# A change to a kernel

A Trainium2 kernel in raw Bass. Each change is traced through the code before it is run; then its result is given, and at the end why.

## The inputs

From the reference program:

~~~python
kernel_name = 'mk_gnn_preln_d2_gnn_r8_0325d6'
~~~

The reference program's inputs, by name, type and shape:

~~~text
x: float32 [6250, 256]
src: int32 [100000]
dst: int32 [100000]
edge_type_2: int32 [100000]
edge_weight: float32 [100000]
L0_gnn_gat_W: float32 [256, 256]
L0_gnn_att_src: float32 [4, 64]
L0_gnn_att_dst: float32 [4, 64]
L0_gnn_gat_bias: float32 [256]
L0_gnn_prelu1_a: float32 [256]
L0_gnn_Wq: float32 [256, 256]
L0_gnn_bq: float32 [256]
L0_gnn_Wk: float32 [256, 256]
L0_gnn_bk: float32 [256]
L0_gnn_Wv: float32 [256, 256]
L0_gnn_bv: float32 [256]
L0_gnn_Wskip: float32 [256, 256]
L0_gnn_bskip: float32 [256]
L0_gnn_prelu2_a: float32 [256]
L1_gnn_W_src: float32 [256, 256]
L1_gnn_W_dst: float32 [256, 256]
L1_gnn_att_src: float32 [2, 8, 32]
L1_gnn_att_dst: float32 [2, 8, 32]
L1_gnn_bias: float32 [256]
L1_gnn_ln1_g: float32 [256]
L1_gnn_ln1_b: float32 [256]
L1_gnn_ln2_g: float32 [256]
L1_gnn_ln2_b: float32 [256]
L1_gnn_ffn_W1: float32 [1024, 256]
L1_gnn_ffn_b1: float32 [1024]
L1_gnn_ffn_W2: float32 [256, 1024]
L1_gnn_ffn_b2: float32 [256]
~~~

## The kernel

This version passes the check below. Parts that the changes do not touch are left out, as marked.

~~~python
import concourse.bass as bass
from concourse import mybir
from contextlib import ExitStack
F32 = mybir.dt.float32
I32 = mybir.dt.int32
BF16 = mybir.dt.bfloat16
ALU = mybir.AluOpType
ACT = mybir.ActivationFunctionType
DVE_ENGINE = mybir.EngineType.DVE
PE_ENGINE = mybir.EngineType.PE
ACT_ENGINE = mybir.EngineType.Activation
P = 128
# ... lines 13 to 77 left out
def constants(nc, m):
    with ExitStack() as ctx:
        S = Sems(nc, ctx, "const")
        block = ctx.enter_context(nc.Block())
        @block.gpsimd
        def _(pool):
            nc.gpsimd.iota(m.iota[:, :], [[1, P]], base=0, channel_multiplier=0,
                           allow_small_or_imprecise_dtypes=True).then_inc(S["iota"], 1)
            nc.gpsimd.iota(m.pcol[:, :], [[0, 1]], base=0, channel_multiplier=1,
                           allow_small_or_imprecise_dtypes=True).then_inc(S["iota"], 1)
            nc.gpsimd.iota(m.ints[:, :], [[-G, HB]], base=0, channel_multiplier=1).then_inc(S["iota"], 1)
        @block.vector
        def _(dve):
# ... lines 91 to 97 left out
            dve.wait_ge(S["iota"], 3)
            nc.vector.tensor_scalar(m.first_row[:, :], m.ints[:, :], 0, None, ALU.is_equal)
            c.step(nc.vector.tensor_scalar(m.ident[:, :], m.iota[:, :], m.pcol[:, 0:1], None, ALU.is_equal))
# ... lines 101 to 112 left out
        self.tails = 0 if self.dot else width - D
        self.tab = m.tab_of(keys)
DOT_AHEAD = 25
VISIT_END = NBATCH * G
LEAD = 2 * G
TB = 5
HOT = 6
EXPAND_AT = (0, 0, 0, 0, 2, 4, 6, 7, 8, 10, 11, 12, 14, 15, 16, 16, 16)
def edge_pass(nc, m, dram, ph):
    H, R, X, Y, K, T = ph.H, ph.R, ph.X, ph.Y, ph.keys, ph.tails
    RQ = max(R, 32)
    ps = m.psum
    groups = RING // QUARTER
    SB = 3 if ph.typed else 4
    sum_banks = (0, 1, 2, 7) if ph.dot else range(SB)
    exp_banks = (3, 4, 5)
    per_bank = G if not ph.typed else G // 2
    def sum_ps(v):
        return ps[:, sum_banks[v % SB], 0:ph.WS]
    def expanded_at(g):
        return ps[:, 4 + g // per_bank, (g % per_bank) * 3 * K:(g % per_bank + 1) * 3 * K]
    weight_bank = 5 if ph.name == "gat" else 3
    raw_weights = ps[:, weight_bank, 0:R].rearrange("p (g h) -> p g h", g=G)
    row_weights = ps[:, weight_bank, P:P + R].rearrange("p (g h) -> p g h", g=G) if ph.typed else raw_weights
    shrink = m.shrink[:, 0:H] if ph.dot else ps[:, weight_bank, 2 * P:2 * P + H]
    logit_ps = ps[0:R, 6, 0:P]
    max_ps = ps[:, 6, P:P + R]
    grow_ps = ps[:, 6, 2 * P:2 * P + H]
    shifted, raw = m.shifted[:, 0:R], m.raw[:, 0:R]
    def logit(k):
        return m.logit[:, k % 2 * G:(k % 2 + 1) * G] if ph.dot else m.logit[:, 0:R]
    def by_visit(ap):
        return ap.rearrange("p (h g) -> p g h", h=H)
    def column(k, a):
        return m.tables[:, k % TB, a * G:(a + 1) * G]
    def onehot_at(v):
        return m.onehots[:, v % 4, :] if ph.dot else m.onehots[:, v % 8, :]
    hot = 2 if ph.dot else HOT
    def onehot_t(k):
        if ph.dot or k % HOT >= 4:
            return m.onehot_t[:, k % 2, :]
        return m.hot_ring.bitcast(BF16)[:, k % HOT, :]
    turned_onehots = ps[:, 7, 0:4 * P]
    def scaled_at(k):
        return Y[:, k % 2 * G:(k % 2 + 1) * G, :]
    def tails_at(k):
        return m.tails[:, k % 2, :, 0:T]
    def tile_at(slot, width):
        return X[:, bass.ds(slot, 1), 0:width].rearrange("p a w -> p (a w)")
    def slots_of(engine, v, n):
        at = v // G * RECORD + v % G
        return nc.values_load_multi_w_load_instructions(
            m.index[32:33, at:at + n], engines=[engine], min_val=0, max_val=RING - 1,
            skip_runtime_bounds_check_because="a tile's place in the ring is its number modulo the ring")[1]
    def need_of(engine, v):
        at = v // G * RECORD + G + v % G // QUARTER
        return nc.values_load_multi_w_load_instructions(m.index[32:33, at:at + 1], engines=[engine], min_val=1, max_val=NT)[1]
    def needs_of(engine, k):
        at = k * RECORD + G
        return nc.values_load_multi_w_load_instructions(m.index[32:33, at:at + 4], engines=[engine], min_val=1, max_val=NT)[1]
    with ExitStack() as ctx:
        S = Sems(nc, ctx, ph.name)
        block = ctx.enter_context(nc.Block())
        def batch_at(v):
            k, g = (v + G) // G, v % G
            return k if 0 <= k < NBATCH else None, g
        @block.sync
        def _(sp):
            for q in range(NTQ):
                f = q - LAG
                last = None
                if 0 <= f < NTQ - groups:
                    last = sp.value_load(m.index[64:65, f:f + 1], min_val=1, max_val=VISIT_END)
                sp.wait_ge(S[f"rows{q % groups}"], 16 * (q // groups * QUARTER + min(QUARTER, NT - q * QUARTER)))
                sp.sem_inc(S["arrived"], QUARTER)
                if last is not None:
                    sp.wait_ge(S["summed" if ph.dot else "scaled"], last)
                    sp.sem_inc(S["freed"], 1)
        @block.gpsimd
        def _(pool):
# ... lines 193 to 200 stand in the diff
                if k >= TB:
                    if ph.dot:
                        act.wait_ge(S["distance"], (k + 1 - TB) * G)
                    else:
                        act.wait_ge(S["scaled"], (k + 1 - TB) * G)
                act.dma_start(m.tables[:, k % TB, :], dram.tables[k // (P // G), :, k % (P // G), :]).then_inc(S[f"tables{k % TB}"], 16)
            def load_onehots(k):
                if k >= hot:
                    if ph.dot:
                        act.wait_ge(S["expanded"], (k - 1) * G)
                    else:
                        act.wait_ge(S["onehots_turned"], (k + 1 - HOT) * 4)
                act.dma_start(onehot_t(k), dram.onehot_t[k, :, :]).then_inc(S[f"onehot_t{k % hot}"], 16)
            def load_positions(k):
                if k >= 2:
                    act.wait_ge(S["onehot_t"], k - 1)
                act.dma_start(m.rel_row.bitcast(BF16)[:, k % 2, :], dram.rel16[k * G * P:(k + 1) * G * P].rearrange("(a n) -> a n", a=1).to_broadcast([P, G * P])).then_inc(S[f"positions{k % 2}"], 16)
            def store_onehots(k):
                act.wait_ge(S["onehot_t"], k + 1)
                act.dma_start(dram.onehot_t[k, :, :], onehot_t(k)).then_inc(S[f"onehot_stored{k % HOT}"], 16)
            def load_segments(k):
                if k >= 2:
                    act.wait_ge(S["maxes"], k - 1)
                act.dma_start(m.seg[0:R, k % 2, :], dram.segs[k * G:(k + 1) * G, :].unsqueeze(0).to_broadcast([H, G, SEG])).then_inc(S[f"segments{k % 2}"], 16)
                act.dma_start(m.joins[0:RQ:32, k % 2, :], dram.joins[k:k + 1, :, :, :].rearrange("k a t g -> k (a t g)").to_broadcast([RQ // 32, 4 * 2 * G])).then_inc(S[f"joins{k % 2}"], 16)
            def transfers(v):
                for first_at, transfer in {"gat": [(9 - 5 * G, load_positions), (9 - 3 * G, store_onehots), (-2 * G, load_segments), (4 - 2 * G, load_tables)],
                                           "attn": [(9 - 3 * G, load_onehots), (-2 * G, load_segments), (4 - 2 * G, load_tables)],
                                           "typed": [(8 - 4 * G, load_onehots), (-2 * G, load_segments), (4 - 2 * G, load_tables)]}[ph.name]:
                    k, g = divmod(v - first_at, G)
                    if g == 0 and 0 <= k < NBATCH:
                        transfer(k)
            def copy_tails(v):
                k, g = divmod(v, G)
                if g == 0 and k >= 2:
                    act.wait_ge(S["with_high"], k - 1)
                if g % QUARTER == 0:
                    act.wait_ge(S["arrived"], needs[g // QUARTER])
                nc.scalar.activation(tails_at(k)[:, g, :], X[:, bass.ds(slots[g], 1), D:D + T].rearrange("p a w -> p (a w)"), ACT.Copy).then_inc(S["tails"], 1)
            def weigh(k):
                act.wait_ge(S["shifted"], k + 1)
                if k:
                    act.wait_ge(S["rescaled"], k)
                    if not ph.dot:
                        act.wait_ge(S["scaled"], k * G)
                nc.scalar.activation(shrink, grow_ps, ACT.Exp, scale=m.first_hot[:, k:k + 1]).then_inc(S["shrink"], 1)
                if ph.dot:
                    nc.scalar.activation(m.weight[:, k % 2, 0:G], shifted, ACT.Exp).then_inc(S["weights"], 1)
                    act.wait_ge(S["weights"], k + 1)
                    nc.scalar.activation(m.neg_weight[:, k % 2, 0:G], m.weight[:, k % 2, 0:G], ACT.Copy, scale=-1.0).then_inc(S["neg"], 1)
                    act.wait_ge(S["neg"], k + 1)
                else:
                    nc.scalar.activation(raw_weights, by_visit(shifted), ACT.Exp).then_inc(S["weights"], 1)
                    nc.scalar.activation(scaled_at(k)[:, :, D:D + H], by_visit(shifted), ACT.Exp).then_inc(S["denominators"], 1)
            def distance(v):
                k, g = divmod(v, G)
                if g == 0:
                    act.wait_ge(S[f"tables{k % TB}"], (k // TB + 1) * 16)
                if v >= SB + 1:
                    act.wait_ge(S["added"], v - SB)
                nc.scalar.activation(m.dist[:, v % 4, :], m.iota[:, :], ACT.Abs, scale=-1.0,
                                     bias=column(k, 0)[:, g:g + 1]).then_inc(S["distance"], 1)
            def onehot(v):
                k, g = divmod(v, G)
                act.wait_ge(S["distance"], v + 1)
                if v == VISIT_END - 1:
                    act.wait_ge(S["added"], v - 3)
                nc.scalar.activation(m.onehots[:, v % 4, :], m.dist[:, v % 4, :], ACT.Relu,
                                     scale=m.neg_weight[:, k % 2, g:g + 1], bias=m.weight[:, k % 2, g:g + 1]).then_inc(S["onehot"], 1)
            def spacing(k):
                act.wait_ge(S[f"positions{k % 2}"], (k // 2 + 1) * 16)
                at = m.rel_row.bitcast(BF16)[:, k % 2, :]
                nc.scalar.activation(at, at, ACT.Abs, scale=-1.0, bias=m.pcol[:, 0:1]).then_inc(S["spacing"], 1)
            def transposed_onehot(k):
                act.wait_ge(S["spacing"], k + 1)
                if k >= HOT:
                    act.wait_ge(S["onehots_turned"], (k + 1 - HOT) * 4)
                    act.wait_ge(S[f"onehot_stored{k % HOT}"], k // HOT * 16)
                nc.scalar.activation(onehot_t(k), m.rel_row.bitcast(BF16)[:, k % 2, :], ACT.Relu, scale=-1.0, bias=m.ones[:, 0:1]).then_inc(S["onehot_t"], 1)
            def copy_onehots(j):
# ... lines 281 to 634 left out
def layernorm_stats(nc, dve, S, x, st, b, idle, tag="ln"):
# ... lines 636 to 640 left out
def inverse_root(nc, pool, S, m, st, b, tag="ln"):
    use(pool, S[tag + "_var"], b)
    nc.gpsimd.tensor_tensor(st[:, 9:10], st[:, 8:9], m.half[:, :], ALU.pow).then_inc(S[tag + "_rstd"], 1)
def visits_and_nodes_in(nc, m, args, dram):
# ... lines 645 to 647 left out
    before = [v_.take(NV // 2).bitcast(BF16) for _ in range(2)]
# ... lines 649 to 678 left out
    with ExitStack() as ctx:
        S = Sems(nc, ctx, "first")
# ... lines 681 to 743 left out
        def _(pool):
# ... lines 745 to 752 left out
            nc.gpsimd.iota(v_idx, [[P, VC]], base=0, channel_multiplier=1,
                           allow_small_or_imprecise_dtypes=True).then_inc(S["iota"], 1)
            nc.gpsimd.iota(v_row, [[1, NV]], base=0, channel_multiplier=0,
                           allow_small_or_imprecise_dtypes=True).then_inc(S["iota"], 1)
            nc.gpsimd.iota(m.head_int[:, 0:2 * H0], [[P, 2], [-64, H0]], base=0, channel_multiplier=1).then_inc(S["iota"], 1)
# ... lines 758 to 893 left out
        def _(dve):
# ... lines 895 to 921 left out
            dve.wait_ge(S["iota"], 3)
# ... lines 923 to 931 left out
                nc.vector.tensor_scalar(before[c % 2], v_row, v_end[:, c:c + 1], None, ALU.is_gt).then_inc(S["before"], 1)
# ... lines 933 to 1030 left out
def exponentials(nc, act, S, t, blocks=slice(0, NB), group=0):
# ... lines 1032 to 1034 left out
def head_shares(nc, m, dve, S, H, src_at, dst_at, eps, t, keep, own, meanwhile=None, blocks=slice(0, NB), group=0):
# ... lines 1036 to 1080 left out
        S = Sems(nc, ctx, "mid")
# ... lines 1082 to 1211 left out
def nodes_between(nc, m, args, dram, sp_):
# ... lines 1213 to 1224 left out
    with ExitStack() as ctx:
        S = Sems(nc, ctx, "between")
# ... lines 1227 to 1245 left out
        def _(pool):
            nc.gpsimd.iota(m.head_int[:, 0:2 * H2], [[P, 2], [-32, H2]], base=0, channel_multiplier=1).then_inc(S["iota"], 1)
# ... lines 1248 to 1340 left out
        def _(dve):
# ... lines 1342 to 1387 left out
            dve.wait_ge(S["iota"], 1)
# ... lines 1389 to 1409 left out
        S = Sems(nc, ctx, "ffn")
# ... lines 1411 to 1542 left out
                nc.vector.tensor_tensor(z[:, p % 2, :], z[:, p % 2, :], rows["ln1_g"], ALU.mult).then_inc(S["zg"], 1)
                use(dve, S["zg"], b)
                use(dve, S["turned"], b, U)
                use(dve, S["v_sum"], b, U)
                nc.vector.tensor_tensor(u[:, p, :], z[:, p % 2, :], rows["ln1_b"], ALU.add).then_inc(S["u"], 1)
            def residual(b, p):
                use(dve, S["down"], b)
                use(dve, S["vn"], b, 2)
                if first(b):
                    dve.wait_ge(S["b2"], 16)
                nc.vector.tensor_tensor(v[:, p % 2, :], ps[:, 6 + p % 2, 0:D], rows["b2"], ALU.add).then_inc(S["v"], 1)
                use(dve, S["v"], b)
                nc.vector.tensor_tensor(v[:, p % 2, :], v[:, p % 2, :], u[:, p, :], ALU.add).then_inc(S["v_sum"], 1)
                use(dve, S["v_sum"], b)
                layernorm_stats(nc, dve, S, v[:, p % 2, :], st2[:, p, :], b, idle, "l2")
            def output(b, p):
                use(dve, S["l2_rstd"], b)
                vacated(dve, S[f"out_stored{p}"], b, p)
                nc.vector.tensor_scalar(o[:, p, :], v[:, p % 2, :], st2[:, p, 6:7], st2[:, p, 9:10], ALU.subtract, ALU.mult).then_inc(S["vn"], 1)
            head_shares(nc, m, dve, S, H2, 0, 2 * H2, 0.0, t, keep, own, None, groups[0])
            dve.wait_ge(S["keep_share"], 1)
            node_blocks(dve, (7, output), (2, normalize), (5, residual), (0, attention))
class Held:
    pass
def build_program(nc, x, edges, weights, src_by_edge, gat_W, att_src0, att_dst0, gat_bias, prelu1, Wq_t, bq, Wk_t, Wv, bv, Wskip, bskip, prelu2,
                  W_src, W_src_t, W_dst, att_src1, att_dst1, bias1, ln1_g, ln1_b, ln2_g, ln2_b, W1_t, b1, W2_t, b2, out):
    args = Held()
    (args.x, args.gat_W, args.att_src0, args.att_dst0, args.gat_bias, args.prelu1) = (x, gat_W, att_src0, att_dst0, gat_bias, prelu1)
    (args.Wq_t, args.bq, args.Wk_t, args.Wv, args.bv, args.Wskip, args.bskip, args.prelu2) = (Wq_t, bq, Wk_t, Wv, bv, Wskip, bskip, prelu2)
    (args.W_src, args.W_src_t, args.W_dst, args.att_src1, args.att_dst1, args.bias1) = (W_src, W_src_t, W_dst, att_src1, att_dst1, bias1)
    (args.ln1_g, args.ln1_b, args.ln2_g, args.ln2_b, args.W1_t, args.b1, args.W2_t, args.b2, args.out) = (ln1_g, ln1_b, ln2_g, ln2_b, W1_t, b1, W2_t, b2, out)
    m, dram = Held(), Held()
    dram.edges, dram.weights, args.src_by_edge = edges, weights, src_by_edge
    with ExitStack() as ctx:
        def sb(name, shape, dt=F32):
            return ctx.enter_context(nc.sbuf_tensor(name, shape, dt))
        def dr(name, shape, dt=F32):
            return nc.dram_tensor(name, shape, dt, kind="Internal").ap()
        dram.rel16 = dr("visit_positions", [NV * P], BF16)
        dram.onehot_t = dr("onehots", [NBATCH, P, G * P], BF16)
        dram.scal = dr("visit_scalars", [3, NV])
        dram.tables = dr("edge_tables", [VC, P, P // G, A * G])
        dram.by_column = dr("visit_places", [4 * NV], I32)
        dram.by_quarter = dr("quarter_places", [NV], I32)
        dram.segs = dr("visit_segments", [NV, SEG])
        dram.joins = dr("visit_joins", [NV // G, 4, 2, G])
        dram.t0 = dr("table_gat", [NP, T0])
        dram.t1 = dr("table_attn", [NP, W1])
        dram.t2 = dr("table_typed", [NP, T2])
        dram.skip = dr("skip_rows", [NP, D])
        dram.x2 = dr("x_after_layer0", [NP, D])
        dram.h1 = dr("h_layer1", [NP, D])
        m.big = sb("big", [P, BIGW])
        m.arena = m.big[:, 0:ARENA]
        m.acc = sb("acc", [P, NB * WA])
        m.index, m.src = sb("index", [P, NBATCH * RECORD], I32), sb("src_by_edge", [P, NT + 1], I32)
        kept = Space(m.big[:, :], RING * T2 + YR * WA)
        small_tab = kept.take(NB * 3 * H2)
        m.rel_row = kept.take(2, G * P // 2)
        m.self_logit = kept.take(NB, 4 * H2)
        m.hot_ring = Space(m.big[:, :], kept.at).take(HOT - 2, G * P // 2)
        def tab_of(keys):
            whole = m.big[:, ARENA:BIGW] if keys == WQ else small_tab
            return whole.bitcast(BF16)[:, 0:NB * 3 * keys].rearrange("p (b s k) -> p b s k", b=NB, s=3)
        m.tab_of = tab_of
        m.iota, m.pcol, m.ident = sb("iota", [P, P]), sb("pcol", [P, 1]), sb("ident", [P, P])
        m.ident16 = sb("ident16", [P, P], BF16)
        m.half, m.ones = sb("half", [P, 1]), sb("ones", [P, P])
        m.ints, m.head_int = sb("ints", [P, HB], I32), sb("head_int", [P, 2 * HB], I32)
        m.first_row = sb("first_row", [P, HB])
        m.first_hot, m.cont = sb("first_hot", [P, NBATCH]), sb("cont", [P, NBATCH])
        m.tables, m.seg, m.joins = sb("tables", [P, TB, A * G]), sb("seg", [P, 2, SEG]), sb("joins", [P, 2, 4 * 2 * G])
        m.onehot_t = sb("onehot_t", [P, 2, G * P], BF16)
        m.onehots = sb("onehots_or_distances", [P, 8, P])
        m.dist = m.onehots[:, 4:8, :]
        m.raw, m.logit, m.shifted = sb("raw", [P, P]), sb("logit", [P, P]), sb("shifted", [P, P])
        m.ahead, m.local, m.with_first, m.seg_max = sb("ahead", [P, P]), sb("local", [P, P]), sb("with_first", [P, P]), sb("seg_max", [P, P])
        m.ends, m.ends_t = sb("ends", [P, 64]), sb("ends_t", [P, 64])
        m.runs, m.outer = sb("runs", [P, 68]), sb("outer", [P, 64])
        m.joined, m.joined_t = sb("joined", [P, 96]), sb("joined_t", [P, 2, 96])
# ... lines 1623 to 1628 stand in the diff
        m.psum = ctx.enter_context(nc.psum_tensor("psum", [P, 8, 512], F32))
        constants(nc, m)
        visits_and_nodes_in(nc, m, args, dram)
        edge_pass(nc, m, dram, Phase(m, "gat", H0, dram.t0, T0, W0, H0))
        nodes_mid(nc, m, args, dram, Space(m.arena))
        edge_pass(nc, m, dram, Phase(m, "attn", 1, dram.t1, W1, WQ, WQ))
        nodes_between(nc, m, args, dram, Space(m.arena))
        edge_pass(nc, m, dram, Phase(m, "typed", H2, dram.t2, T2, WA, 2 * H2))
        nodes_ffn(nc, m, args, dram, Space(m.arena))
_INS = ["x", "edges", "weights", "src_by_edge", "L0_gnn_gat_W", "L0_gnn_att_src", "L0_gnn_att_dst", "L0_gnn_gat_bias", "L0_gnn_prelu1_a",
        "Wq_by_output", "L0_gnn_bq", "Wk_by_output", "L0_gnn_Wv", "L0_gnn_bv", "L0_gnn_Wskip", "L0_gnn_bskip",
        "L0_gnn_prelu2_a", "L1_gnn_W_src", "W_src_by_input", "L1_gnn_W_dst", "L1_gnn_att_src", "L1_gnn_att_dst", "L1_gnn_bias", "L1_gnn_ln1_g",
        "L1_gnn_ln1_b", "L1_gnn_ln2_g", "L1_gnn_ln2_b", "ffn_W1_by_input", "L1_gnn_ffn_b1", "ffn_W2_by_input", "L1_gnn_ffn_b2"]
def kernel(**inputs):
    import numpy as _np
    import concourse.bacc as _bacc
    from concourse import mybir as _mybir
    from concourse.bass_utils import run_bass_kernel_spmd as _run
    def tiled(a, fill):
        return _np.concatenate([a, _np.full((NT + 1) * P - a.shape[0], fill, a.dtype)]).reshape(NT + 1, P)
    given = {k: _np.ascontiguousarray(v) for k, v in inputs.items()}
    dst = given["dst"]
    given["edges"] = _np.stack([tiled(dst, PAD_NODE), tiled(dst[1:], PAD_NODE),
                                tiled(given["edge_type_2"], 0)], axis=1).reshape(NT + 1, 3 * P)
    given["src_by_edge"] = tiled(given["src"], 0).T
    given["weights"] = tiled(given["edge_weight"], 0)
    given["Wq_by_output"] = given["L0_gnn_Wq"].T
    wk, bk = given["L0_gnn_Wk"], given["L0_gnn_bk"]
    given["Wk_by_output"] = _np.concatenate([wk.T, bk[:, None]], axis=1)
    given["W_src_by_input"] = given["L1_gnn_W_src"].T
    given["ffn_W1_by_input"] = given["L1_gnn_ffn_W1"].T
    given["ffn_W2_by_input"] = given["L1_gnn_ffn_W2"].T
    given["x"] = _np.concatenate([given["x"], _np.zeros((NP - N, D), given["x"].dtype)])
    nc = _bacc.Bacc("TRN2", target_bir_lowering=False, num_devices=1)
    arrays, args = {}, []
    for name in _INS:
        a = _np.ascontiguousarray(given[name])
        arrays[f"in_{name}_dram"] = a
        args.append(nc.dram_tensor(f"in_{name}_dram", a.shape, _mybir.dt.from_np(a.dtype), kind="ExternalInput").ap())
    args.append(nc.dram_tensor("out_0_dram", (NP, D), _mybir.dt.float32, kind="ExternalOutput").ap())
    build_program(nc, *args)
    r = _run(nc, [arrays], core_ids=[0])
    return r.results[0]["out_0_dram"][:N]
~~~

## The check

Each version is built for the chip and then run in the instruction-level simulator with its race detector on. The run must end, and the outputs must be finite and agree with the reference within bounds. A version can fail by a data race, a semaphore race, a deadlock, NaN or inf, wrong values, a read of memory that it has not written, or a refusal by the build. The simulator fills memory that was never written with NaN and refuses most reads of bytes that still belong to an earlier tile.

## Change 1, to the kernel above

~~~diff
--- before.py
+++ after.py
@@ -193,8 +193,11 @@
             for t in range(NT):
                 if t >= RING and t % QUARTER == 0:
                     pool.wait_ge(S["freed"], t // QUARTER - groups + 1)
+                if t:
+                    pool.wait_ge(S["paused"], t)
                 pool.indirect_dma_start(X[:, t % RING, :], None, ph.table,
                                         bass.IndirectOffsetOnAxis(ap=m.src[:, t:t + 1], axis=0)).then_inc(S[f"rows{t // QUARTER % groups}"], 16)
+                nc.gpsimd.iota(m.pause[:, :], [[1, P]], base=0, channel_multiplier=0, allow_small_or_imprecise_dtypes=True).then_inc(S["paused"], 1)
         @block.scalar
         def _(act):
             def load_tables(k):
@@ -1623,6 +1626,7 @@
         m.grown, m.growth, m.shrink = sb("grown", [P, 1]), sb("growth", [P, HB]), sb("shrink", [P, HB])
         m.weight, m.neg_weight = sb("weight", [P, 2, G]), sb("neg_weight", [P, 2, G])
         scratch = sb("dot_products", [P, 3 * WQ])
+        m.pause = sb("pause", [P, P])
         m.junk = scratch[:, :].rearrange("p (a w) -> p a w", a=3)
         m.tails = scratch[:, 0:2 * G * TAIL].rearrange("p (k g t) -> p k g t", k=2, g=G)
         m.both = scratch[:, 2 * G * TAIL:2 * G * TAIL + G * 2 * HB].rearrange("p (g h) -> p g h", g=G)
~~~

### Trace

1. The diff, hunk by hunk.
 - Hunk 1, `edge_pass`, the `block.gpsimd` loop: adds `pool.wait_ge(S["paused"], t)` for t > 0 ahead of each gather. After the gather it adds `nc.gpsimd.iota(m.pause[:, :], ...)` incrementing `S["paused"]` by 1. The gather, its ring slot `t % RING`, and its `rows` semaphore keep their text.
 - Hunk 2, `build_program`: adds `m.pause = sb("pause", [P, P])`, F32, 512 bytes per partition. It stands after `scratch` and before the views of it.

2. Count for `paused`, first trips.
 - t=0: no wait on it, gather into slot 0, then iota 0 raises `paused` to 1 on completion.
 - t=1: the wait needs 1, which iota 0 gives; gather, then iota 1 gives 2.
 - t=2: the wait needs 2.
 - In general t iotas stand before trip t's wait and each adds 1, so the value asked for is exactly the number already issued. At t = NT-1 the wait needs NT-1 and NT-1 iotas are ahead of it. The last iota takes the value to NT with no waiter.
 - Every increment is by 1 on a compute instruction, and no DMA adds to this semaphore. A wait cannot be met early by another source: with t issued, value t means all of them are complete.

3. Could this wait join a cycle? An iota has no input and waits on nothing except its queue position. Ahead of it in trip t are `freed` and `paused`.
 - At t = RING the first `freed` wait needs RING // QUARTER - groups + 1. Since groups = RING // QUARTER, that is 1.
 - The sync engine gives it after `arrived` and `last`, which depend on gathers of earlier tiles. Those were issued before the `freed` wait, and their own gates were iotas 0 to RING-1.
 - No iota depends on a consumer, and no consumer reads `paused`. At the last quarter the same holds, because gathers still leave in order of t. The dependency graph gains only Pool-to-Pool edges pointing backwards in time, so no cycle forms.

4. Do two iotas collide on `m.pause`? All write the same 128 partitions by 128 columns. The Trainium skill's GPSIMD page says consecutive Pool instructions are not a barrier between the Q7 cores, and that a wait on the producer's completion semaphore orders them. Iota t comes after `wait_ge(S["paused"], t)`, which covers iota t-1 and everything before. The write-after-write within a pass is therefore ordered.

5. What about pass to pass? The last iota of "gat" has no wait on `paused`, and trip 0 of "attn" writes `m.pause` again. Between them lie the end of one `nc.Block()`, the whole of `nodes_mid`, and a new `Sems(nc, ctx, ph.name)`. The body of `Sems` lies in lines 13 to 77, left out, so how its semaphores are cleared cannot be read. The printed structure puts each set within its own block and context. The `constants` block likewise hands iota-written buffers on to later blocks. Nothing printed shows an unordered pair, though this is the least visible point.

6. Does the added instruction alter the gather? The gather reads `m.src[:, t:t + 1]` and writes `X[:, t % RING, :]`; the iota touches neither. `m.pause` is its own `sb` allocation, not a view of `m.big` or `scratch`, so ring rows and `tails` are not overlapped. Gathers still overlap in flight: `paused` says nothing of DMA completion, and the sync engine still counts `16 * (...)` on `rows{q % groups}` with full quarter totals.

7. Is the iota legal? Its form `[[1, P]], base=0, channel_multiplier=0, allow_small_or_imprecise_dtypes=True` into F32 [P, P] matches the `m.iota` write in `constants`. The destination is SBUF, which Pool may write. Values 0 to 127 are finite, and `m.pause` is never read. The name is set in `build_program` before `constants` and before the first `edge_pass`.

8. Space and semaphores. The growth is 512 bytes per partition; `BIGW`, `WQ` and others are not printed, so the total cannot be formed. One more semaphore per pass is asked for inside a context that closes with the pass; 256 exist, and the count in use is not visible. Sharing the SBUF port with VectorE can make one side block for an instruction, which costs time and changes no data.

9. Weighing. No fault was met on the printed lines. The change slows gather issue with a dummy iota each trip and leaves the results alone. The riskiest new access is the repeated write of `m.pause`, closed by `pool.wait_ge(S["paused"], t)`. The remaining doubt is unseen SBUF or semaphore headroom and the block boundary. The forecast is a pass.

Verdict before the run: it passes the check (chance of passing: 90 in 100).

### Result

The version passed the check. It also gave the right result on a Trainium2 chip.

## Why change 1 passed

A near version failed with a data race:

~~~text
RaceCondition: Single-core race (core 0)
WRITE(pause) without proper synchronization with prior op WRITE(pause) which is Pool instruction #76, but this WRITE is only synchronized with Pool instructions through #74.
Prior Instruction I-4650 :  PL Iota out=[dt.float32@pause_set:[[128, 128], [1, 128]]] pattern=[[1, 128]] base=0 channel_multiplier=0 
Current Instruction I-4654 :  PL Iota out=[dt.float32@pause_set:[[128, 128], [1, 128]]] pattern=[[1, 128]] base=0 channel_multiplier=0 
~~~

From that version to this one:

~~~diff
--- before.py
+++ after.py
@@ -194,7 +194,9 @@
                 if t >= RING and t % QUARTER == 0:
                     pool.wait_ge(S["freed"], t // QUARTER - groups + 1)
+                if t:
+                    pool.wait_ge(S["paused"], t)
                 pool.indirect_dma_start(X[:, t % RING, :], None, ph.table,
                                         bass.IndirectOffsetOnAxis(ap=m.src[:, t:t + 1], axis=0)).then_inc(S[f"rows{t // QUARTER % groups}"], 16)
-                nc.gpsimd.iota(m.pause[:, :], [[1, P]], base=0, channel_multiplier=0, allow_small_or_imprecise_dtypes=True)
+                nc.gpsimd.iota(m.pause[:, :], [[1, P]], base=0, channel_multiplier=0, allow_small_or_imprecise_dtypes=True).then_inc(S["paused"], 1)
         @block.scalar
         def _(act):
~~~

The easiest place to break is the iota added to each trip. Every trip writes the same 128 partitions by 128 columns of `m.pause`, so each write after the first follows an earlier write of the same bytes on the Pool queue.

In this version the iota carries `.then_inc(S["paused"], 1)`, and the next trip waits with `pool.wait_ge(S["paused"], t)` before its gather and its iota. Before trip t's wait exactly t iotas have been issued, each adding 1. The value t therefore means that all of them have completed.

The near version has neither the increment nor the wait. Its message names the pair: I-4650 and I-4654, both `PL Iota` to `pause_set` over `[[128, 128], [1, 128]]`. The prior write is Pool instruction #76, while the current one is synchronized only through #74. Program order on the queue did not count as ordering.

The deciding rule, that a Pool write over an earlier Pool write of the same bytes needs synchronization (here a completion wait), comes from the message. The Trainium skill's GPSIMD page says that consecutive Pool instructions are not a barrier and prescribes the same wait, though its stated case is a read of partitions that a different core wrote. Here all the iotas have the same shape and start. This version passed in the simulator and gave the right result on a chip. The near version on a chip: not run.

The trace in hindsight. The forecast was right. Step 4 decided it: the repeated write of `m.pause` is ordered by the wait on all earlier iotas. Step 2 supplies the count, and t increments against a wait for t holds on recount.

Step 3 is false where it says "No iota depends on a consumer". From t = RING on, an iota stands behind the `freed` wait, which the sync engine feeds only after `S["summed" if ph.dot else "scaled"]` reaches `last`. Step 3 is also off by one where it gives the gates of the earlier gathers as iotas 0 to RING-1: gather t waits for iotas 0 to t-1, so gathers 0 to RING-1 are gated by iotas 0 to RING-2 only. Its conclusion that no cycle forms still holds, since the added wait asks only for iotas already issued ahead of it on Pool, so the edges gained are Pool-to-Pool and point backwards.

Step 5 rested on the left-out body of `Sems`, and step 8 left the space and semaphore totals open. The pass settles that this build fits and that the checker found no race between passes.

To carry over. When a change makes a Pool instruction rewrite the same scratch buffer in a loop, check that each write is ordered behind the completion of the one before, by a wait that covers it (here each write raises a semaphore and the next write waits for the full count) or an explicit drain, because queue order alone was refused here.
